# A change to a kernel

A Trainium2 kernel in Tile for eight cores. Each change is traced through the code before it is run; then its result is given, and at the end why.

## The inputs

From the reference program:

~~~python
kernel_name = 'mk_adaln_ffn_d1_seqx_r4_6d815f'
~~~

The reference program's inputs, by name, type and shape, before any split over the cores:

~~~text
x: bfloat16 [64, 64, 256]
cond_512: bfloat16 [64, 128]
L0_cond_down_project: bfloat16 [256, 64]
L0_cond_down_gamma: bfloat16 [128, 64]
L0_cond_down_beta: bfloat16 [128, 64]
L0_cond_up_project: bfloat16 [64, 256]
L0_cond_up_gamma: bfloat16 [128, 256]
L0_cond_up_beta: bfloat16 [128, 256]
L0_ffn_attn_norm_w: bfloat16 [256]
L0_ffn_ffn_norm_w: bfloat16 [256]
L0_ffn_qkv_w: bfloat16 [256, 1536]
L0_ffn_qkv_b: bfloat16 [1536]
L0_ffn_proj_w: bfloat16 [1024, 256]
L0_ffn_proj_b: bfloat16 [256]
L0_ffn_attn_sink: bfloat16 [16]
L0_ffn_gate_w: bfloat16 [256, 32]
L0_ffn_gate_b: bfloat16 [32]
L0_ffn_W_up: bfloat16 [32, 256, 512]
L0_ffn_W_down: bfloat16 [32, 256, 256]
~~~

## The kernel

This version passes the check below.

~~~python
import numpy as np
import concourse.bass as bass
from concourse import mybir
from concourse.libnrt import PhysicalAddress, get_dma_mask_from_physical, logical_to_physical_core_id
BF = mybir.dt.bfloat16
F16 = mybir.dt.float16
F32 = mybir.dt.float32
AF = mybir.ActivationFunctionType
ALU = mybir.AluOpType
AX = mybir.AxisListType
def input_shard_spec():
    ax = ("core_a", "core_b", "hbm")
    return {"x": (ax, None, None), "cond_512": (ax, None)}
def const_tables():
    pos = np.arange(64, dtype=np.float32) / 32.0
    inv = (1.0 / 150000.0 ** (np.arange(0, 64, 2, dtype=np.float32) / 64.0)).astype(np.float32)
    f = inv[:, None] * pos[None, :]
    cos = np.repeat(np.cos(f), 2, axis=0)
    sin = np.repeat(np.sin(f), 2, axis=0)
    cos = np.concatenate([cos, cos], 0)
    sin = np.concatenate([sin, sin], 0)
    rope = np.stack([cos, sin, cos / 8, sin / 8, sin / 8, -cos / 8], 1)
    ident = np.eye(128, dtype=np.float32)
    q = np.arange(128) % 64
    mask = np.where(np.arange(64)[None, :] > q[:, None], -1e30, 0.0).astype(np.float32)
    tri = (np.arange(128)[:, None] < np.arange(32)[None, :]).astype(np.float32)
    ev = np.arange(128, dtype=np.float32)[:, None]
    iota = np.broadcast_to(np.arange(128, dtype=np.float32)[None, :], (128, 128))
    return np.concatenate([ident, rope.reshape(128, 384), mask, tri, ev, iota], 1).astype(np.float32)
def bc(ap, axis, n):
    a = ap.unsqueeze(axis)
    shp = list(a.shape)
    shp[axis] = n
    return a.to_broadcast(shp)
def kernel(tc, ins, outs):
    nc = tc.nc
    E = 32
    x, cond = ins["x"], ins["cond_512"]
    L = {k[3:]: v for k, v in ins.items() if k.startswith("L0_")}
    import contextlib
    with contextlib.ExitStack() as st:
        wp = st.enter_context(tc.sbuf_pool(name="wp", bufs=1))
        bp = st.enter_context(tc.sbuf_pool(name="bp", bufs=1))
        sp = st.enter_context(tc.sbuf_pool(name="sp", bufs=2))
        pp = st.enter_context(tc.psum_pool(name="pp", bufs=3))
        cur = [0]
        nc.scalar.preload_act_table_set("natural_log_exp_and_others") if hasattr(nc.scalar, "preload_act_table_set") else nc.preload_act_table_set("natural_log_exp_and_others")
        def bank(dt=F32, shape=(128, 512), g=None):
            return pp.tile(list(shape), dt, name=f"bk{cur[0] if g is None else g}")
        def W(shape, dt, name):
            return wp.tile(list(shape), dt, name=name)
        ya = pp.tile([128, 4, 256], F32, name="ya", bufs=1)
        ones = W([128, 128], BF, "ones")
        nc.vector.memset(ones[:], 1.0)
        for _ in range(7):
            nc.tensor.matmul(ya[:, 0:2, :].rearrange("p i n -> p (i n)"), ones[:], bc(ones[:], 1, 4), start=True, stop=True, skip_group_check=True)
        x_sb = bp.tile([128, 4, 256], BF, name="x_sb")
        cond_sb = W([8, 128], BF, "cond_sb")
        ctab = W([128, 128], F32, "ctab")
        ctr = bp.tile([128, 609], F32, name="big")
        dgb = W([128, 2, 64], BF, "dgb")
        ugb = W([128, 2, 256], BF, "ugb")
        pd = W([128, 2, 64], BF, "pd")
        pu = W([128, 256], BF, "pu")
        wq = W([128, 2, 512], BF, "wq")
        wqs = bp.tile([128, 4096], BF, name="yT")
        wqv = wqs[:, 0:2048].rearrange("p (k n) -> p k n", k=2)
        qbv = W([1, 256], BF, "qbv")
        wo = W([128, 8, 256], BF, "wo")
        wg = W([128, 2, 32], BF, "wg")
        gb = W([1, 32], BF, "gb")
        wup = W([128, E, 2, 512], BF, "wup")
        wdn = W([128, E, 2, 256], BF, "wdn")
        tabs = nc.inline_tensor(const_tables(), name="ctabs")
        qkvb = L["ffn_qkv_b"]
        vr = W([24, 64], BF, "vr")
        nr = W([6, 128], BF, "nr")
        srow = W([1, 16], BF, "srow")
        nc.sync.dma_start(out=x_sb[:], in_=x[:, :, :].flatten().rearrange("(i p d) -> p i d", p=128, d=256))
        nc.scalar.dma_start(out=cond_sb[:], in_=cond[:, :])
        nc.sync.dma_start(out=ctab[:, 0:128], in_=tabs[:, 0:128])
        nc.sync.dma_start(out=ctr[:], in_=tabs[:, 128:737])
        nc.scalar.dma_start(out=dgb[:, 0, :], in_=L["cond_down_gamma"][:, :])
        nc.scalar.dma_start(out=dgb[:, 1, :], in_=L["cond_down_beta"][:, :])
        nc.scalar.dma_start(out=pd[:], in_=L["cond_down_project"][:, :].rearrange("(k p) h -> p k h", p=128))
        nc.sync.dma_start(out=ugb[:, 0, :], in_=L["cond_up_gamma"][:, :])
        nc.sync.dma_start(out=ugb[:, 1, :], in_=L["cond_up_beta"][:, :])
        nc.sync.dma_start(out=pu[0:64, :], in_=L["cond_up_project"][:, :])
        nc.sync.dma_start(out=pu[64:128, :], in_=L["cond_up_project"][:, :])
        nc.sync.dma_start(out=wqv, in_=L["ffn_qkv_w"][:, 0:1024].rearrange("(k p) n -> p k n", p=128))
        nc.sync.dma_start(out=wq[:], in_=L["ffn_qkv_w"][:, 1024:1536].rearrange("(k p) n -> p k n", p=128))
        nc.gpsimd.dma_start(out=nr[0:2, :], in_=L["ffn_attn_norm_w"][:].rearrange("(k p) -> k p", p=128))
        nc.gpsimd.dma_start(out=nr[2:4, :], in_=L["ffn_ffn_norm_w"][:].rearrange("(k p) -> k p", p=128))
        nc.gpsimd.dma_start(out=nr[4:6, :], in_=L["ffn_proj_b"][:].rearrange("(k p) -> k p", p=128))
        nc.gpsimd.dma_start(out=vr[:], in_=qkvb[:].rearrange("(r d) -> r d", d=64))
        nc.gpsimd.dma_start(out=srow[:], in_=L["ffn_attn_sink"][:].unsqueeze(0))
        nc.gpsimd.dma_start(out=qbv[:], in_=qkvb[1280:1536].unsqueeze(0))
        nc.gpsimd.dma_start(out=gb[:], in_=L["ffn_gate_b"][:].unsqueeze(0))
        wov = L["ffn_proj_w"][:, :].rearrange("(g h r d) n -> h d g r n", g=2, h=2, r=4)
        for hh in range(2):
            for g in range(2):
                nc.sync.dma_start(out=wo[hh * 64:hh * 64 + 64, g * 4:g * 4 + 4, :], in_=wov[hh][:, g])
        nc.sync.dma_start(out=wg[:], in_=L["ffn_gate_w"][:, :].rearrange("(k p) n -> p k n", p=128))
        for e in range(0, E, 4):
            nc.sync.dma_start(out=wup[:, e:e + 4].rearrange("p e k n -> p (e k) n"),
                              in_=L["ffn_W_up"][e:e + 4].rearrange("e (k p) n -> p (e k) n", p=128))
            nc.sync.dma_start(out=wdn[:, e:e + 4].rearrange("p e k n -> p (e k) n"),
                              in_=L["ffn_W_down"][e:e + 4].rearrange("e (k p) n -> p (e k) n", p=128))
        idb = W([128, 128], BF, "idb")
        idh = W([128, 128], F16, "idh")
        rope = W([128, 6, 64], F16, "rope")
        maskt = W([128, 64], BF, "maskt")
        nc.vector.tensor_copy(idb[:], ctab[:, 0:128])
        nc.gpsimd.tensor_copy(idh[:], ctab[:, 0:128])
        nc.gpsimd.tensor_copy(rope[:].rearrange("p a b -> p (a b)"), ctr[:, 0:384])
        nc.gpsimd.tensor_copy(maskt[:], ctr[:, 384:448])
        S0, S1, S2, N1, ST = 20, 17, 13, 76, 4
        SS = S1 + S2
        trib = W([32, 32], BF, "trib")
        nc.gpsimd.tensor_copy(trib[:], ctr[0:32, 448:480])
        iop = W([32, N1], F32, "iop")
        nc.gpsimd.tensor_scalar(iop[:], ctr[0:32, 481:481 + N1], 1.0, None, op0=ALU.add)
        evb = W([32, 1], BF, "evb")
        nc.gpsimd.tensor_copy(evb[:], ctr[0:32, 480:481])
        tvb = W([32, 4], BF, "tvb")
        for i in range(4):
            nc.gpsimd.memset(tvb[:, i:i + 1], float(i))
        onesf = W([128, 128], F32, "onesf")
        nc.vector.memset(onesf[:], 1.0)
        nhalf = W([128, 1], F32, "nhalf")
        nc.vector.memset(nhalf[:], -0.5)
        vrr = W([24, 64], BF, "vrr")
        v2_ = vr[:].rearrange("p (j t) -> p t j", t=2)
        r2_ = vrr[:].rearrange("p (j t) -> p t j", t=2)
        nc.gpsimd.tensor_scalar(r2_[:, 0], v2_[:, 1], -1.0, None, op0=ALU.mult)
        nc.gpsimd.tensor_copy(r2_[:, 1], v2_[:, 0])
        wkr = W([128, 2, 256], BF, "wkr")
        for k in range(2):
            src = wq[:, k, 0:256].rearrange("p (j t) -> p t j", t=2)
            dst = wkr[:, k, :].rearrange("p (j t) -> p t j", t=2)
            nc.gpsimd.tensor_scalar(dst[:, 0], src[:, 1], -1.0, None, op0=ALU.mult)
            nc.gpsimd.tensor_copy(dst[:, 1], src[:, 0])
        wqp = W([128, 2, 8, 128], BF, "wqp")
        condT = W([128, 8], BF, "condT")
        t = bank(BF, (128, 1024))
        nc.tensor.transpose(t[:, 0:8], cond_sb[:], idb[0:8, 0:8])
        nc.vector.tensor_copy(condT[:], t[:, 0:8])
        xT = W([128, 2, 512], BF, "xT")
        t = bank(BF, (128, 1024))
        for k in range(2):
            for i in range(4):
                nc.tensor.transpose(t[:, k * 512 + i * 128:k * 512 + i * 128 + 128], x_sb[:, i, k * 128:k * 128 + 128], idb[:])
        for k in range(2):
            nc.scalar.copy(xT[:, k, :], t[:, k * 512:k * 512 + 512])
        cdx = sp.tile([128, 8, 64], BF, name=f"ab{cur[0]}", bufs=2)
        nc.vector.tensor_copy(cdx[:], bc(condT[:], 2, 64))
        wd = sp.tile([128, 2, 8, 64], BF, name=f"pT{cur[0]}", bufs=1)
        dbb = sp.tile([128, 8, 64], BF, name=f"kt{cur[0]}", bufs=2)
        for hb in range(2):
            t = bank()
            t4 = t[:].rearrange("p (b two h) -> p b two h", b=4, two=2)
            for b in range(4):
                bb = hb * 4 + b
                nc.tensor.matmul(t[:, b * 128:b * 128 + 128], condT[:, bb:bb + 1].to_broadcast([128, 128]),
                                 dgb[:].rearrange("p a h -> p (a h)"), start=True, stop=True)
            nc.vector.tensor_tensor(wd[:, :, hb * 4:hb * 4 + 4, :], bc(pd[:], 2, 4), bc(t4[:, :, 0, :], 1, 2), op=ALU.mult)
            nc.scalar.copy(dbb[:, hb * 4:hb * 4 + 4, :], t4[:, :, 1, :])
        act = W([128, 4, 64], BF, "act")
        t = bank()
        for i in range(4):
            for par in range(2):
                b = 2 * i + par
                o = t[par * 64:par * 64 + 64, i * 64:i * 64 + 64]
                for n, lhs in enumerate([wd[:, 0, b, :], wd[:, 1, b, :], dbb[:, b, :], dbb[:, b, :]]):
                    nc.tensor.matmul(o, lhs, xT[:, n % 2, b * 64:b * 64 + 64], start=(n == 0), stop=(n == 3))
        nc.scalar.activation(act[:].rearrange("p i t -> p (i t)"), t[:, 0:256], AF.Relu)
        h0 = bp.tile([128, 2, 512], F32, name="h0")
        wu = sp.tile([128, 4, 256], BF, name="p20", bufs=1)
        ubb = sp.tile([128, 4, 256], BF, name="p21", bufs=1)
        for i in range(4):
            t = bank()
            nc.tensor.matmul(t[:], cdx[:, 2 * i:2 * i + 2, :].rearrange("p a h -> p (a h)"),
                             ugb[:].rearrange("p a h -> p (a h)"), start=True, stop=True)
            nc.vector.tensor_tensor(wu[:, i, :], pu[:], t[:, 0:256], op=ALU.mult)
            nc.scalar.copy(ubb[:, i, :], t[:, 256:512])
        for par in range(2):
            t = bank()
            t4 = t[:].rearrange("p (d i q) -> p d i q", d=2, i=4)
            ph = slice(par * 64, par * 64 + 64)
            for d in range(2):
                nc.tensor.matmul(t4[:, d], idb[:], xT[:, d, :].rearrange("p (i a q) -> p a i q", a=2, q=64)[:, par],
                                 start=(d == 0), stop=False, skip_group_check=True)
            for d in range(2):
                for i in range(4):
                    for lhs in (wu, ubb):
                        nc.tensor.matmul(t4[:, d, i, :], lhs[ph, i, d * 128:d * 128 + 128],
                                         act[ph, i, :], start=False, stop=True, skip_group_check=True)
            for d in range(2):
                o = h0[:, d, :].rearrange("p (i a q) -> p a i q", a=2, q=64)[:, par]
                if par == 0:
                    nc.scalar.copy(o, t4[:, d])
                else:
                    nc.vector.tensor_copy(o, t4[:, d])
        vec = W([128, 26], F32, "vec")
        t = bank(BF, (128, 1024))
        for hh in range(2):
            nc.tensor.transpose(t[hh * 64:hh * 64 + 64, 0:24], vr[:], idb[0:24, 0:24])
            nc.tensor.transpose(t[hh * 64:hh * 64 + 64, 24:48], vrr[:], idb[0:24, 0:24])
        nc.tensor.transpose(t[:, 48:54], nr[:], idb[0:6, 0:6])
        t2 = bank()
        for hh in range(2):
            nc.tensor.matmul(t2[hh * 64:hh * 64 + 64, 0:16], ones[0:1, 0:64], srow[:], start=True, stop=True)
        nc.tensor.matmul(t2[:, 16:48], ones[0:1, :], gb[:], start=True, stop=True)
        for hh in range(2):
            hs = slice(hh * 64, hh * 64 + 64)
            nc.vector.tensor_copy(vec[hs, 0:8].rearrange("p (g r) -> p g r", g=2),
                                  t[hs, 0:16].rearrange("p (g h r) -> p h g r", g=2, h=2)[:, hh])
            nc.vector.tensor_copy(vec[hs, 8:10], t[hs, 16 + hh:20:2])
            nc.vector.tensor_copy(vec[hs, 10:12], t[hs, 40 + hh:44:2])
            nc.vector.tensor_copy(vec[hs, 18:26].rearrange("p (g r) -> p g r", g=2),
                                  t2[hs, 0:16].rearrange("p (g h r) -> p h g r", g=2, h=2)[:, hh])
        nc.vector.tensor_copy(vec[:, 12:18], t[:, 48:54])
        gbb = W([128, 32], F32, "gbb")
        nc.vector.tensor_copy(gbb[:], t2[:, 16:48])
        qbf = vec[:, 0:8]
        kbf = [vec[:, 8:10], vec[:, 10:12]]
        nwf = vec[:, 12:16].rearrange("p (a k) -> p a k", a=2)
        pbf = vec[:, 16:18]
        sinkf = vec[:, 18:26]
        for k in range(2):
            for g in range(2):
                nc.vector.tensor_copy(wqp[:, k, g * 4:g * 4 + 4, :].rearrange("p r (h d) -> p r h d", h=2),
                                      wqv[:, k, g * 512:g * 512 + 512].rearrange("p (h r d) -> p r h d", h=2, r=4))
        wgs = W([128, 2, 32], F32, "wgs")
        for k in range(2):
            nc.gpsimd.tensor_scalar(wgs[:, k, :], wg[:, k, :], nwf[:, 1, k:k + 1], None, op0=ALU.mult)
        epsc = W([128, 1], F32, "epsc")
        nc.gpsimd.memset(epsc[:], 1e-5)
        rst = {}
        rtok = {}
        def rms_a(src, g, fast=True, tok=False, mid=None):
            cur[0] = g
            ts = slice(g * 256, g * 256 + 256)
            sq = sp.tile([128, 2, 256], BF, name=f"sq{g}", bufs=1)
            if False:
                nc.scalar.activation(sq[:], src[:, :, ts], AF.Square, scale=1.0 / 16)
            else:
                for k in range(2):
                    nc.scalar.activation(sq[:, k, :], src[:, k, ts], AF.Square, scale=1.0 / 16)
            t = bank()
            if fast:
                if tok:
                    for j in range(2):
                        for k in range(2):
                            nc.tensor.matmul(t[:, 256 + j:257 + j], sq[:, k, j * 128:j * 128 + 128], ones[:, 0:1], start=(k == 0), stop=(k == 1))
                    rs = rtok[g] = sp.tile([128, 2], F32, name=f"rs{g}", bufs=1)
                    nc.scalar.activation(rs[:], t[:, 256:258], AF.Ln, bias=epsc[:])
                    nc.scalar.activation(rs[:], rs[:], AF.Exp, scale=-0.5)
                    if mid:
                        mid()
                for k in range(2):
                    nc.tensor.matmul(t[:, 0:256], ones[:], sq[:, k, :], start=(k == 0), stop=(k == 1))
                rb = sp.tile([128, 256], F32, name=f"dg{g}", bufs=1)
                nc.scalar.activation(rb[:], t[:, 0:256], AF.Ln, bias=epsc[:])
                nc.scalar.activation(rb[:], rb[:], AF.Exp, scale=-0.5)
                rst[g] = rb
                return
            for j in range(2):
                for k in range(2):
                    nc.tensor.matmul(t[:, 256 + j:257 + j], sq[:, k, j * 128:j * 128 + 128], ones[:, 0:1], start=(k == 0), stop=(k == 1))
            rs = sp.tile([128, 2], F32, name=f"rs{g}", bufs=1)
            nc.vector.tensor_scalar(rs[:], t[:, 256:258], 1e-5, None, op0=ALU.add)
            nc.gpsimd.tensor_tensor(rs[:], rs[:], nhalf[:].to_broadcast([128, 2]), op=ALU.pow)
            rst[g] = rtok[g] = rs
        def rms_b(src, out, wsel, g, fast=True, eng=None, part=None):
            cur[0] = g
            ts = slice(g * 256, g * 256 + 256)
            if fast or part == 1:
                rb = rst[g]
            else:
                dg = sp.tile([128, 256], F32, name=f"dg{g}", bufs=1)
                for j in range(2):
                    nc.vector.tensor_scalar(dg[:, j * 128:j * 128 + 128], ctab[:, 0:128], rst[g][:, j:j + 1], None, op0=ALU.mult)
                rb = bank()
                for j in range(2):
                    nc.tensor.matmul(rb[:, j * 128:j * 128 + 128], onesf[:], dg[:, j * 128:j * 128 + 128], start=True, stop=True)
                rst[g] = rb
            if part == 0:
                return
            if eng is not None:
                for k in range(2):
                    eng.tensor_tensor(out[:, k, ts], xw[:, k, :], rb[:, 0:256], op=ALU.mult)
                return
            for k in range(2):
                nc.vector.scalar_tensor_tensor(out[:, k, ts], src[:, k, ts], nwf[:, wsel, k:k + 1], rb[:, 0:256], op0=ALU.mult, op1=ALU.mult)
        hT = bp.tile([128, 2, 512], F16, name="hT")
        h2 = bp.tile([128, 2, 512], F16, name="h2")
        v_sb = W([128, 4, 256], F16, "v_sb")
        kr = W([128, 2, 2, 512], F16, "kr")
        qr = bp.tile([128, 8, 2, 512], F16, name="big")
        yT = bp.tile([128, 4096], F16, name="yT")[:].rearrange("p (c t) -> p c t", c=8)
        x2 = h0
        kst, qst = {}, {}
        def k_mm(g, gp):
            cur[0] = g
            ts = slice(g * 256, g * 256 + 256)
            ab = sp.tile([128, 2, 256], F16, name=f"ab{g}", bufs=2)
            t = bank()
            for w in range(2):
                for k in range(2):
                    lhs = wq[:, k, gp * 128:gp * 128 + 128] if w == 0 else wkr[:, k, gp * 128:gp * 128 + 128]
                    nc.tensor.matmul(t[:, w * 256:w * 256 + 256], lhs, hT[:, k, ts], start=(k == 0), stop=(k == 1))
            for w in range(2):
                nc.scalar.activation(ab[:, w, :], t[:, w * 256:w * 256 + 256], AF.Identity, bias=kbf[w][:, gp:gp + 1])
            kst[g, gp] = ab
        def k_rope(g, gp):
            ts = slice(g * 256, g * 256 + 256)
            ab = kst[g, gp]
            for s in range(2):
                tt = sp.tile([128, 2, 256], F16, name=f"kt{g}", bufs=2)
                nc.vector.tensor_tensor(tt[:].rearrange("p w (b t) -> p w b t", b=4), ab[:].rearrange("p w (b t) -> p w b t", b=4),
                                        bc(rope[:, 2 + 2 * s:4 + 2 * s, :], 2, 4), op=ALU.mult)
                nc.vector.tensor_tensor(kr[:, gp, s, ts], tt[:, 0, :], tt[:, 1, :], op=ALU.add)
        def q_mm(g, c0):
            cur[0] = g
            ts = slice(g * 256, g * 256 + 256)
            t = bank()
            qa = qst[g, c0] = sp.tile([128, 2, 256], F16, name=f"qa{g}", bufs=2 + 2 * g)
            for c in (c0, c0 + 1):
                for k in range(2):
                    nc.tensor.matmul(t[:, (c - c0) * 256:(c - c0) * 256 + 256], wqp[:, k, c, :], hT[:, k, ts], start=(k == 0), stop=(k == 1))
            for c in (c0, c0 + 1):
                nc.scalar.activation(qa[:, c - c0, :], t[:, (c - c0) * 256:(c - c0) * 256 + 256], AF.Identity, bias=qbf[:, c:c + 1])
        def q_rope(g, c0):
            ts = slice(g * 256, g * 256 + 256)
            qa = qst[g, c0]
            for c in (c0, c0 + 1):
                nc.vector.tensor_tensor(qr[:, c, :, ts].rearrange("p s (b t) -> p s b t", b=4),
                                        bc(qa[:, c - c0, :].rearrange("p (b t) -> p b t", b=4), 1, 2),
                                        bc(rope[:, 0:2, :], 2, 4), op=ALU.mult)
        def vpart(g):
            cur[0] = g
            t = bank()
            for i in (2 * g, 2 * g + 1):
                o = t[:, (i % 2) * 256:(i % 2) * 256 + 256]
                for k in range(2):
                    nc.tensor.matmul(o, hT[:, k, i * 128:i * 128 + 128], wq[:, k, 256:512], start=(k == 0), stop=False)
                nc.tensor.matmul(o, ones[0:1, :], qbv[:], start=False, stop=True)
            nc.scalar.copy(v_sb[:, 2 * g:2 * g + 2, :], t[:].rearrange("p (i n) -> p i n", i=2))
        p2s = {}
        sst = {}
        def qk(b):
            cur[0] = b // 4
            if b % 2 == 0:
                p2s[b // 2] = sp.tile([128, 8, 2, 64], F16, name=f"p2{cur[0]}", bufs=1)
            S = bank(F32, (128, 8, 64))
            nc.tensor.matmul(S[:].rearrange("p c k -> p (c k)"), idb[:], bc(maskt[:], 1, 8), start=True, stop=False, skip_group_check=True)
            for c in range(8):
                for s in range(2):
                    for hh in range(2):
                        hs = slice(hh * 64, hh * 64 + 64)
                        nc.tensor.matmul(S[hs, c, :], qr[hs, c, s, b * 64:b * 64 + 64], kr[hs, c // 4, s, b * 64:b * 64 + 64],
                                         start=False, stop=True, skip_group_check=True)
            sst[b] = dict(S=S)
        def smax(*bs):
            for b in bs:
                cur[0] = b // 4
                mx = sst[b]["mx"] = sp.tile([128, 8], F32, name=f"mx{cur[0]}", bufs=3)
                nc.vector.tensor_reduce(mx[:], sst[b]["S"][:], axis=AX.X, op=ALU.max)
            for b in bs:
                cur[0] = b // 4
                mx = sst[b]["mx"]
                nc.vector.tensor_tensor(mx[:], mx[:], sinkf, op=ALU.max)
                es = sst[b]["es"] = sp.tile([128, 8], F32, name=f"es{cur[0]}", bufs=3)
                nc.gpsimd.tensor_tensor(es[:], sinkf, mx[:], op=ALU.subtract)
        def sexp(*bs):
            for b in bs:
                cur[0] = b // 4
                mx = sst[b]["mx"]
                dd = sp.tile([128, 512], F32, name=f"dd{cur[0]}", bufs=2)
                nc.vector.tensor_tensor(dd[:].rearrange("p (c k) -> p c k", c=8), sst[b]["S"][:], bc(mx[:], 2, 64), op=ALU.subtract)
                es = sst[b]["es"]
                pe = sst[b]["pe"] = sp.tile([128, 8, 64], F16, name=f"pe{cur[0]}", bufs=3 - cur[0])
                nc.scalar.activation(pe[:].rearrange("p c k -> p (c k)"), dd[:], AF.Exp)
                nc.scalar.activation(es[:], es[:], AF.Exp)
        def snorm(*bs, split=False):
            sms = []
            for b in bs:
                cur[0] = b // 4
                sm = sp.tile([128, 8], F32, name=f"sm{cur[0]}", bufs=2)
                nc.vector.tensor_reduce(sm[:], sst[b]["pe"][:], axis=AX.X, op=ALU.add)
                sms.append(sm)
            for b, sm in zip(bs, sms):
                nc.vector.tensor_tensor(sm[:], sm[:], sst[b]["es"][:], op=ALU.add)
            for b, sm in zip(bs, sms):
                nc.vector.reciprocal(sm[:], sm[:])
            for b, sm in zip(bs, sms):
                eng = nc.vector if split and b % 2 else nc.gpsimd
                eng.tensor_tensor(p2s[b // 2][:, :, b % 2, :], sst[b]["pe"][:], bc(sm[:], 2, 64), op=ALU.mult)
        pTs = {}
        def turnp(i):
            cur[0] = i // 2
            p2 = p2s[i]
            pT = pTs[i] = sp.tile([128, 8, 128], F16, name=f"pT{cur[0]}", bufs=1)
            t = bank(F16, (128, 1024))
            ts = (t, bank(F16, (128, 1024)) if i == 1 else t)
            for c in range(8):
                nc.tensor.transpose(ts[c // 4][:, c * 128:c * 128 + 128], p2[:, c].rearrange("p a k -> p (a k)"), idh[:])
            for gp in range(2):
                t = ts[gp]
                cp = nc.vector.tensor_copy if gp and i == 1 else nc.scalar.copy
                cp(pT[:, gp * 4:gp * 4 + 4].rearrange("p c t -> p (c t)"), t[:, gp * 512:gp * 512 + 512])
        def attend(i):
            cur[0] = i // 2
            pT = pTs[i]
            for par in range(2):
                yp = bank()
                y4 = yp[:].rearrange("p (g r q) -> p g r q", g=2, r=4)
                ps = slice(par * 64, par * 64 + 64)
                for gp in range(2):
                    for hh in range(2):
                        nc.tensor.matmul(y4[hh * 64:hh * 64 + 64, gp], v_sb[ps, i, (2 * gp + hh) * 64:(2 * gp + hh) * 64 + 64],
                                         pT[ps, gp * 4:gp * 4 + 4, hh * 64:hh * 64 + 64], start=True, stop=True, skip_group_check=True)
                b = 2 * i + par
                cp = nc.vector.tensor_copy if par and i == 1 else nc.scalar.copy
                cp(yT[:, :, b * 64:b * 64 + 64], yp[:].rearrange("p (c q) -> p c q", c=8))
        msk = W([128, 4, 32], BF, "msk")
        cw = W([128, 4, 32], BF, "cw")
        cT = W([32, 512], BF, "cT")
        acb = W([32, 4], BF, "acb")
        slot = W([32, 6], F32, "slot")
        sel0 = W([32, 2, S0], BF, "sel0")
        sel1 = W([32, 4, N1], BF, "sel1")
        CF = S0 + SS
        csel = W([128, CF + N1], F32, "csel")
        L1 = 2 * S0
        LF = L1 + 2 * SS
        LN = LF + 2 * N1
        lst = W([1, LN + 8], mybir.dt.int32, "lst")
        pst = {}
        def proj_mm(i, ds=(0, 1)):
            g = i // 2
            cur[0] = g
            if g not in pst:
                pst[g] = bank()
            t = pst[g]
            for d in ds:
                o = t[:, d * 256 + (i % 2) * 128:d * 256 + (i % 2) * 128 + 128]
                for c in range(8):
                    nc.tensor.matmul(o, wo[:, c, d * 128:d * 128 + 128], yT[:, c, i * 128:i * 128 + 128], start=(c == 0), stop=(c == 7))
        def proj_x2(g):
            ts = slice(g * 256, g * 256 + 256)
            t = pst[g]
            for d in range(2):
                nc.vector.scalar_tensor_tensor(x2[:, d, ts], t[:, d * 256:d * 256 + 256], pbf[:, d:d + 1], h0[:, d, ts], op0=ALU.add, op1=ALU.add)
        def residual(g):
            for i in (2 * g, 2 * g + 1):
                for d in range(2):
                    o = ya[:, i, d * 128:d * 128 + 128]
                    nc.tensor.matmul(o, x2[:, d, i * 128:i * 128 + 128], ctab[:, 0:128], start=(i % 2 == 0 and d == 0), stop=True, skip_group_check=True)
                    nc.tensor.matmul(o, xT[:, d, i * 128:i * 128 + 128], idb[:], start=False, stop=True, skip_group_check=True)
        gst = {}
        def gate_raw(g, js=(0, 1)):
            cur[0] = g
            if ("raw", g) not in gst:
                gst["raw", g] = bank()
            lg = gst["raw", g]
            for i in (2 * g + j for j in js):
                o = lg[:, (i % 2) * 32:(i % 2) * 32 + 32]
                for k in range(2):
                    nc.tensor.matmul(o, x2[:, k, i * 128:i * 128 + 128], wgs[:, k, :], start=(k == 0), stop=(k == 1))
        def gate_a(g, fill=None):
            cur[0] = g
            lg = gst["raw", g]
            lgs = sp.tile([128, 2, 32], F32, name=f"lgs{g}", bufs=1)
            m8 = sp.tile([128, 2, 8], F32, name=f"m8{g}", bufs=1)
            for j in range(2):
                nc.vector.scalar_tensor_tensor(lgs[:, j, :], lg[:, j * 32:j * 32 + 32], rtok[g][:, j:j + 1], gbb[:], op0=ALU.mult, op1=ALU.add)
            gi = slice(2 * g, 2 * g + 2)
            for j in range(2):
                nc.vector.max(m8[:, j, :], lgs[:, j, :])
            nc.vector.tensor_tensor(msk[:, gi, :], lgs[:], bc(m8[:, :, 3], 2, 32), op=ALU.is_ge)
            t = bank()
            for j in range(2):
                nc.tensor.matmul(t[0:32, j:j + 1], msk[:, 2 * g + j, :], ones[:, 0:1], start=True, stop=True)
            if fill:
                fill[0]()
            nc.vector.tensor_scalar(acb[:, gi], t[0:32, 0:2], 0.5, None, op0=ALU.is_ge)
            gd = sp.tile([128, 2, 32], F32, name=f"gd{g}", bufs=1)
            nc.vector.tensor_tensor(gd[:], lgs[:], bc(m8[:, :, 0], 2, 32), op=ALU.subtract)
            nc.scalar.activation(gd[:], gd[:], AF.Exp)
            gst[g] = gd
            if fill:
                fill[1]()
        def gate_b(g, fill=None):
            cur[0] = g
            gi = slice(2 * g, 2 * g + 2)
            rk = bank()
            a0, a1 = acb[:, 2 * g:2 * g + 1], acb[:, 2 * g + 1:2 * g + 2]
            nc.tensor.matmul(rk[0:32, 0:2], trib[:], acb[:, gi], start=True, stop=g == 1, skip_group_check=True)
            if g == 0:
                nc.tensor.matmul(rk[0:32, 1:2], ones[0:32, 0:32], a0, start=False, stop=True, skip_group_check=True)
                nc.tensor.matmul(rk[0:32, 2:3], ones[0:32, 0:32], a0, start=False, stop=True, skip_group_check=True)
                nc.tensor.matmul(rk[0:32, 2:3], ones[0:32, 0:32], a1, start=False, stop=True, skip_group_check=True)
                nc.vector.scalar_tensor_tensor(slot[:, 4:6], rk[0:32, 0:2], 1.0, acb[:, gi], op0=ALU.add, op1=ALU.mult)
                nc.vector.tensor_tensor(sel0[:], bc(iop[:, 0:S0], 1, 2), bc(slot[:, 4:6], 2, S0), op=ALU.is_equal)
                if fill:
                    fill()
                lists(sel0, [0, 1], 0, 0, S0)
                nc.vector.tensor_scalar(ov[:], rk[0:32, 2:3], -float(S0), 0.0, op0=ALU.add, op1=ALU.max)
                nc.gpsimd.tensor_scalar(slot[:, 0:2], slot[:, 4:6], -float(S0), None, op0=ALU.add)
                nc.gpsimd.tensor_scalar(ov[:], ov[:], 1.0, None, op0=ALU.add)
            else:
                nc.vector.scalar_tensor_tensor(slot[:, 2:3], rk[0:32, 0:1], ov[:], acb[:, 2:3], op0=ALU.add, op1=ALU.mult)
                nc.vector.scalar_tensor_tensor(slot[:, 3:4], rk[0:32, 1:2], 1.0, acb[:, 3:4], op0=ALU.add, op1=ALU.mult)
                nc.vector.tensor_tensor(sel1[:, 0:3, 0:S1], bc(iop[:, 0:S1], 1, 3), bc(slot[:, 0:3], 2, S1), op=ALU.is_equal)
                nc.vector.tensor_tensor(sel1[:, 3, 0:S2], iop[:, 0:S2], slot[:, 3:4].to_broadcast([32, S2]), op=ALU.is_equal)
                if fill:
                    fill()
                lists(sel1, range(3), L1, 0, S1, S2)
        def gate_c0(g):
            if ("gs", g) in gst:
                return
            gd = gst[g]
            nc.vector.tensor_tensor(gd[:], gd[:], msk[:, 2 * g:2 * g + 2, :], op=ALU.mult)
            gs = gst["gs", g] = sp.tile([128, 2], F32, name=f"gs{g}", bufs=1)
            nc.vector.tensor_reduce(gs[:], gd[:], axis=AX.X, op=ALU.add)
        def gate_c(g):
            cur[0] = g
            gi = slice(2 * g, 2 * g + 2)
            gd = gst[g]
            gate_c0(g)
            gs = gst["gs", g]
            nc.vector.reciprocal(gs[:], gs[:])
            nc.vector.tensor_tensor(cw[:, gi, :], gd[:], bc(gs[:], 2, 32), op=ALU.mult)
            t = bank(BF, (128, 1024))
            for j in range(2):
                nc.tensor.transpose(t[0:32, j * 128:j * 128 + 128], cw[:, 2 * g + j, :], idb[:])
            nc.vector.tensor_copy(cT[:, g * 256:g * 256 + 256], t[0:32, 0:256])
        def gate_d(g):
            cur[0] = g
            if g == 0:
                weights(sel0, [0, 1], 0, 0, S0)
            else:
                weights(sel1, range(3), S0, 0, S1, S2)
        ov = W([32, 1], F32, "ov")
        def lists(sel, tiles, base, lo, hi, more=0):
            m = hi - lo
            n = m + more
            t = bank()
            for q in range(2):
                for j, i in enumerate(tiles):
                    nc.tensor.matmul(t[0:1, q * n:q * n + m], evb[:] if q == 0 else tvb[:, i:i + 1], sel[:, i, lo:hi],
                                     start=(j == 0), stop=(j == len(tiles) - 1))
                if more:
                    nc.tensor.matmul(t[0:1, q * n + m:q * n + n], evb[:] if q == 0 else tvb[:, 3:4], sel[:, 3, 0:more], start=True, stop=True)
            nc.vector.tensor_copy(lst[:, base + 2 * lo:base + 2 * (lo + n)].rearrange("p (s q) -> p q s", q=2),
                                  t[0:1, 0:2 * n].rearrange("p (q s) -> p q s", q=2))
        def weights(sel, tiles, base, lo, hi, more=0):
            m = hi - lo
            n = m + more
            t = bank()
            for j, i in enumerate(tiles):
                nc.tensor.matmul(t[:, 0:m], cT[:, i * 128:i * 128 + 128], sel[:, i, lo:hi], start=(j == 0), stop=(j == len(tiles) - 1))
            if more:
                nc.tensor.matmul(t[:, m:n], cT[:, 384:512], sel[:, 3, 0:more], start=True, stop=True)
            nc.vector.tensor_scalar(csel[:, base + lo:base + lo + n], t[:, 0:n], 0.5, None, op0=ALU.mult)
        wupf = wup[:].rearrange("p e k n -> p e (k n)")
        wdnf = wdn[:].rearrange("p e k n -> p e (k n)")
        PE = mybir.EngineType.PE
        def mg():
            st_["r"] += 1
            return st_["r"] % 2 if "both" in st_ else 0
        def up_mm(ve, vt):
            ug = bank(g=mg())
            for k in range(2):
                nc.tensor.matmul(ug[:], h2[:, k, bass.ds(vt * 128, 128)], wupf[:, bass.ds(ve, 1), k * 512:k * 512 + 512].rearrange("p a n -> p (a n)"),
                                 start=(k == 0), stop=(k == 1))
            return ug
        def up(ve, vt, ccol, use_tanh, ug=None):
            if ug is None:
                ug = up_mm(ve, vt)
            if use_tanh:
                tu = sp.tile([128, 512], F32, name="dd0", bufs=2)
                nc.scalar.activation(tu[:, 0:256], ug[:, 256:512], AF.Tanh, scale=0.5)
                if use_tanh == 1:
                    nc.scalar.activation(tu[:, 256:512], ug[:, 0:256], AF.Copy, scale=ccol)
                return ug, tu
            sg = sp.tile([128, 256], BF, name="sg", bufs=2)
            nc.scalar.activation(sg[:], ug[:, 256:512], AF.Silu)
            return ug, sg
        def mix(ug, sg, ccol, use_tanh):
            hm = sp.tile([128, 256], BF, name="hm", bufs=3)
            if use_tanh:
                nc.vector.scalar_tensor_tensor(sg[:, 0:256], sg[:, 0:256], 1.0, ug[:, 256:512], op0=ALU.add, op1=ALU.mult)
                if use_tanh == 1:
                    nc.gpsimd.tensor_tensor(hm[:], sg[:, 0:256], sg[:, 256:512], op=ALU.mult)
                else:
                    nc.vector.scalar_tensor_tensor(hm[:], ug[:, 0:256], ccol, sg[:, 0:256], op0=ALU.mult, op1=ALU.mult)
            else:
                nc.vector.scalar_tensor_tensor(hm[:], ug[:, 0:256], ccol, sg[:], op0=ALU.mult, op1=ALU.mult)
            return hm
        def turn(hm):
            tp = bank(BF, (128, 1024), g=mg())
            for f in range(2):
                nc.tensor.transpose(tp[:, f * 128:f * 128 + 128], hm[:, f * 128:f * 128 + 128], idb[:])
            hT_ = sp.tile([128, 256], BF, name="hmT", bufs=3)
            nc.scalar.copy(hT_[:], tp[:, 0:256])
            return hT_
        def down(ve, vt, hT_):
            for f in range(2):
                nc.tensor.matmul(ya[:, bass.ds(vt, 1), :].rearrange("p a n -> p (a n)"), hT_[:, f * 128:f * 128 + 128],
                                 wdnf[:, bass.ds(ve, 1), f * 256:f * 256 + 256].rearrange("p a n -> p (a n)"),
                                 start=False, stop=True, skip_group_check=True)
        def load(a, n):
            v = nc.values_load_multi_w_load_instructions(lst[0:1, a:a + 2 * n] if isinstance(a, int) else lst[0:1, bass.ds(a, 2 * n)], engines=(PE,), min_val=0, max_val=E - 1,
                                                         skip_runtime_bounds_check_because="an index by construction")[1]
            return [(v[2 * j], nc.s_assert_within(v[2 * j + 1], 0, 3, skip_runtime_bounds_check_because="an index by construction")) for j in range(n)]
        st_ = dict(vals=[], ug={}, hm={}, ht={}, s=0, r=0, pre={})
        NT = S0 + SS
        def form(j):
            return 1 if j < 7 else 2
        def moe(n):
            for _ in range(n):
                s = st_["s"]
                vals, ug, hm, ht = st_["vals"], st_["ug"], st_["hm"], st_["ht"]
                if s < S0 and s % 5 == 0 and s:
                    vals += load(2 * s, 5)
                elif S0 <= s < NT and (s - S0) % 6 == 0:
                    vals += load(L1 + 2 * (s - S0), 6)
                dp = lambda j: 3 if j < S0 + ST else 2
                for j in sorted(hm):
                    if j + dp(j) <= s:
                        ht[j] = turn(hm.pop(j))
                if s < NT:
                    ug[s] = up(*vals[s], csel[:, s:s + 1], form(s), st_["pre"].pop(s, None))
                if 1 <= s < NT + 1:
                    hm[s - 1] = mix(*ug.pop(s - 1), csel[:, s - 1:s], form(s - 1))
                for j in sorted(ht):
                    if j + dp(j) + 1 <= s:
                        down(*vals[j], ht.pop(j))
                st_["s"] += 1
        def warm(n):
            for _ in range(n):
                nc.tensor.matmul(ya[:, 0:2, :].rearrange("p i n -> p (i n)"), idb[:], bc(idb[:], 1, 4), start=True, stop=True, skip_group_check=True)
        def fill(n):
            t = bank(g=1)
            for _ in range(n):
                nc.tensor.matmul(t[:], idb[:], bc(idb[:], 1, 4), start=True, stop=True, skip_group_check=True)
        order = st.enter_context(contextlib.ExitStack())
        order.enter_context(tc.manual_schedule())
        rms_a(h0, 0)
        warm(2)
        rms_b(h0, hT, 0, 0)
        k_mm(0, 0)
        q_mm(0, 0)
        k_mm(0, 1)
        q_mm(0, 2)
        k_rope(0, 0)
        q_rope(0, 0)
        rms_a(h0, 1)
        k_rope(0, 1)
        q_rope(0, 2)
        q_mm(0, 4)
        q_mm(0, 6)
        rms_b(h0, hT, 0, 1)
        q_rope(0, 4)
        q_rope(0, 6)
        vpart(0)
        warm(2)
        qk(0)
        qk(1)
        k_mm(1, 0)
        k_mm(1, 1)
        smax(0, 1)
        sexp(0, 1)
        qk(2)
        q_mm(1, 0)
        qk(3)
        smax(2, 3)
        q_mm(1, 2)
        q_mm(1, 4)
        snorm(0, 1)
        q_mm(1, 6)
        vpart(1)
        sexp(2, 3)
        warm(5)
        snorm(2, 3, split=True)
        turnp(0)
        k_rope(1, 0)
        warm(4)
        attend(0)
        warm(1)
        turnp(1)
        k_rope(1, 1)
        proj_mm(0, (0,))
        attend(1)
        q_rope(1, 0)
        q_rope(1, 2)
        proj_mm(0, (1,))
        proj_mm(1)
        proj_x2(0)
        gate_raw(0, (0,))
        xw = sp.tile([128, 2, 256], F32, name="pT0", bufs=1)
        for k in range(2):
            nc.gpsimd.tensor_scalar(xw[:, k, :], x2[:, k, 0:256], nwf[:, 1, k:k + 1], None, op0=ALU.mult)
        rms_a(x2, 0, tok=True, mid=lambda: gate_raw(0, (1,)))
        q_rope(1, 4)
        warm(3)
        gate_a(0)
        nc.scalar.preload_act_table_set("exp_and_others") if hasattr(nc.scalar, "preload_act_table_set") else nc.preload_act_table_set("exp_and_others")
        rms_b(x2, h2, 1, 0, eng=nc.gpsimd)
        gate_b(0, lambda: (warm(1), gate_c0(0)))
        warm(1)
        st_["vals"] += load(0, 1)
        st_["pre"][0] = up_mm(*st_["vals"][0])
        gate_c(0)
        st_["vals"] += load(2, 4)
        q_rope(1, 6)
        qk(4)
        gate_d(0)
        smax(4)
        moe(1)
        qk(5)
        sexp(4)
        moe(1)
        smax(5)
        qk(6)
        sexp(5)
        residual(0)
        moe(1)
        smax(6)
        snorm(4, 5, split=True)
        moe(1)
        qk(7)
        sexp(6)
        moe(1)
        smax(7)
        turnp(2)
        moe(1)
        sexp(7)
        attend(2)
        moe(1)
        snorm(6, 7, split=True)
        moe(1)
        proj_mm(2)
        moe(1)
        turnp(3)
        moe(1)
        attend(3)
        moe(2)
        proj_mm(3)
        proj_x2(1)
        gate_raw(1)
        rms_a(x2, 1, False)
        residual(1)
        moe(1)
        gate_a(1, (lambda: rms_b(x2, h2, 1, 1, False, part=0), lambda: rms_b(x2, h2, 1, 1, False, part=1)))
        fill(2)
        moe(1)
        gate_b(1, lambda: gate_c0(1))
        fill(1)
        moe(1)
        fill(1)
        gate_c(1)
        moe(1)
        gate_d(1)
        st_["both"] = True
        every = bp.tile([128, 7 * 1024], BF, name="big")
        parts = (every[:, 0:7 * 768].rearrange("p (r i d) -> p r i d", r=7, i=3), every[:, 7 * 768:7 * 1024].rearrange("p (r i d) -> p r i d", r=7, i=1))
        ob = bp.tile([128, 4, 256], BF, name="x_sb")
        out_v = outs[0][:, :, :].flatten().rearrange("(r i p d) -> p r i d", r=8, i=4, p=128)
        cc = st.enter_context(tc.collective(replica_groups=[list(range(8))], shared_outs=[every[:]], sems=2))
        def send(c, tiles):
            n = len(tiles)
            t0 = tiles[0]
            for arm in tc.SwitchCoreId([mybir.EngineType.Pool, mybir.EngineType.SP], n=128):
                r = arm.logical % 8
                root = arm.logical - r
                def phys(q):
                    return logical_to_physical_core_id(root + q, arm.node_id_4)
                def mask(q):
                    return get_dma_mask_from_physical(phys(q), phys(0))
                if r:
                    pa = PhysicalAddress.from_phys(phys(0), node_id=arm.node_id_4)
                    cc.remote_dma(parts[c][:, r - 1].rearrange("p i d -> p (i d)"), ob[:, t0:t0 + n, :].rearrange("p i d -> p (i d)"),
                                  remote_sem=cc.sems[c], pid=pa.pnc, routing_id=pa.rid, dma_engine_mask=mask(r))
                else:
                    if c == 0:
                        cc.wait_entry_barrier(synchronizes=[every[:]])
                    cc.wait_inc(cc.sems[c], sum(bin(mask(q)).count("1") for q in range(1, 8)), acquire=[parts[c]])
                    nc.sync.dma_start(out=out_v[:, 0, t0:t0 + n], in_=ob[:, t0:t0 + n, :])
                    for i in range(n):
                        nc.sync.dma_start(out=out_v[:, 1:8, t0 + i], in_=parts[c][:, :, i])
        def rest(count, first, tiles, cap):
            with tc.If(count > first):
                k = len(tiles)
                a = tiles[0]
                nc.vector.tensor_tensor(sel1[:, a:a + k, first:cap], bc(iop[:, first:cap], 1, k), bc(slot[:, a:a + k], 2, cap - first), op=ALU.is_equal)
                lists(sel1, tiles, LF, first, cap)
                weights(sel1, tiles, CF, first, cap)
                with tc.For_i(first, count, 1) as s:
                    ve, vt = load(s * 2 + LF, 1)[0]
                    c1 = csel[:, bass.ds(s + CF, 1)]
                    down(ve, vt, turn(mix(*up(ve, vt, c1, 2), c1, 2)))
        moe(S0 + 1 - st_["s"])
        t = bank()
        for i in range(3):
            nc.tensor.matmul(t[0:1, 0:1], acb[:, i:i + 1], ones[0:32, 0:1], start=(i == 0), stop=(i == 2))
        nc.tensor.matmul(t[0:1, 1:2], acb[:, 3:4], ones[0:32, 0:1], start=True, stop=True)
        nc.vector.tensor_scalar(lst[:, LN:LN + 1], t[0:1, 0:1], -float(S0), 0.0, op0=ALU.add, op1=ALU.max)
        nc.vector.tensor_copy(lst[:, LN + 1:LN + 2], t[0:1, 1:2])
        moe(3)
        n012, n3 = (nc.values_load(lst[0:1, LN + j:LN + j + 1], min_val=0, max_val=m, skip_runtime_bounds_check_because="a count of flags") for j, m in ((0, N1), (1, 32)))
        moe(S0 + S1 + 3 - st_["s"])
        rest(n012, S1, [0, 1, 2], N1)
        nc.vector.tensor_copy(ob[:, 0, :], ya[:, 0, :])
        moe(1)
        nc.vector.tensor_copy(ob[:, 1, :], ya[:, 1, :])
        moe(1)
        nc.vector.tensor_copy(ob[:, 2, :], ya[:, 2, :])
        send(0, [0, 1, 2])
        moe(NT + 3 - st_["s"])
        rest(n3, S2, [3], 32)
        nc.vector.tensor_copy(ob[:, 3, 0:128], ya[:, 3, 0:128])
        nc.scalar.copy(ob[:, 3, 128:256], ya[:, 3, 128:256])
        send(1, [3])
        order.close()
~~~

## The check

Each version is built for the chip and then run in the instruction-level simulator with its race detector on. The run must end, and the outputs must be finite and agree with the reference within bounds. A version can fail by a data race, a semaphore race, a deadlock, NaN or inf, wrong values, a read of memory that it has not written, or a refusal by the build. The simulator fills memory that was never written with NaN and refuses most reads of bytes that still belong to an earlier tile. Tile gives a tile its slot at its first write; tiles of one tag take their slots in the order in which the code first writes them, while other ready work may be reordered; a deadlock over slots is found when the kernel is built.

## Change 1, to the kernel above

~~~diff
--- before.py
+++ after.py
@@ -628,7 +628,7 @@
                     vals += load(2 * s, 5)
                 elif S0 <= s < NT and (s - S0) % 6 == 0:
                     vals += load(L1 + 2 * (s - S0), 6)
-                dp = lambda j: 3 if j < S0 + ST else 2
+                dp = lambda j: 3
                 for j in sorted(hm):
                     if j + dp(j) <= s:
                         ht[j] = turn(hm.pop(j))
@@ -812,7 +812,7 @@
         nc.vector.tensor_copy(lst[:, LN + 1:LN + 2], t[0:1, 1:2])
         moe(3)
         n012, n3 = (nc.values_load(lst[0:1, LN + j:LN + j + 1], min_val=0, max_val=m, skip_runtime_bounds_check_because="a count of flags") for j, m in ((0, N1), (1, 32)))
-        moe(S0 + S1 + 3 - st_["s"])
+        moe(S0 + S1 + 4 - st_["s"])
         rest(n012, S1, [0, 1, 2], N1)
         nc.vector.tensor_copy(ob[:, 0, :], ya[:, 0, :])
         moe(1)
@@ -820,7 +820,7 @@
         moe(1)
         nc.vector.tensor_copy(ob[:, 2, :], ya[:, 2, :])
         send(0, [0, 1, 2])
-        moe(NT + 3 - st_["s"])
+        moe(NT + 4 - st_["s"])
         rest(n3, S2, [3], 32)
         nc.vector.tensor_copy(ob[:, 3, 0:128], ya[:, 3, 0:128])
         nc.scalar.copy(ob[:, 3, 128:256], ya[:, 3, 128:256])
~~~

### Trace

1. The diff, hunk by hunk:
 - `dp = lambda j: 3` alters the lag of `turn` and `down` for j = 24..49 only, since j < 24 already had 3. It touches tags `hm` (3 slots), `hmT` (3), `bk0`/`bk1` (3 banks each), and the PE values in `vals`.
 - `moe(S0 + S1 + 4 - st_["s"])` runs one more step before `rest(n012, ...)`.
 - `moe(NT + 4 - st_["s"])` ends the loop at s = 54 instead of 53.

2. Are all downs issued before each copy of `ya`? Here S0 = 20, S1 = 17, S2 = 13, NT = 50. Entry j is turned at step j+3 and goes down at j+4. The second hunk leaves `st_["s"]` = 41, so steps 0..40 have run. Entry 36, the last of tiles 0..2, goes down at step 40. The two `moe(1)` calls bring s to 43, and the last call runs 54-43 = 11 steps, 43..53. Entry 49 is mixed at s = 50 (`1 <= s < NT + 1`), turned at 52 and goes down at 53. Nothing is lost or left in `ht`.

3. Can an entry from 37 on still write tile 0 after `ob[:, 0, :]` is copied? An unused slot has an all-zero selection column, so `lists` gives expert 0, tile 0, and `weights` gives csel 0. Its down adds zero to `ya[:, 0]`. Real entries there carry tile 3 from `tvb[:, 3:4]`. The copied value is right either way, and Tile orders the dynamic write against the copy.

4. Does `hm` overflow its three slots? At step s the order is `turn` of s-3, `up` of s, `mix` of s-1. At s = 30: hm[27] is turned, hm[28] stays, hm[29] is written. Two are live across a step, and the new write takes a third slot after hm[27]'s transpose was issued. At the old switch, s = 26, hm[23] and hm[24] were both turned; now only hm[23] is, leaving hm[24] and the new hm[25]. No cycle of waits appears.

5. Does `rest` find room in the middle of the pipeline? After step 40, hm[38] and hm[39] are live (one more than before), along with ht[37], ug[40] and its `dd0` tile. `rest` writes one `hm` in its loop body: slots in use become three of three. The slot it takes was hm[37]'s, whose transpose was issued at step 40, before the If. After the If, step 41 turns hm[38] before mixing hm[40], so that write has a slot too. `hmT` holds ht[37] plus one of three. `dd0` holds the tile of 40 plus one of two; the tile of 39 was consumed by the mix at step 40. This closes with no spare slot in `hm`, yet no write waits on a later reader.

6. Do the PSUM tags change? In the `both` phase a steady step calls `mg()` twice, for `turn` and then `up`, so each kind stays on one tag. The former double turn at s = 26 swapped the tags; now they do not swap there. An `up` tag has at most ug[s-1] and ug[s] live, two of three banks. Turn banks are released by `nc.scalar.copy`. In `rest` the two `bank()` calls, one `up` and one `turn` meet at most ug[40]. Past s = 49 the steps of `moe` allocate banks only for turns. No PSUM tile is shared in a new way, so the PSUM collision rule of the Trainium skill meets no new pair outside Tile's tracking.

7. Do PE registers run out, since values live one step longer? At s = 26 the passing code already held entries 22..25 plus 26..31, ten pairs, with `n012` and `n3` loaded. Now s = 32 holds 28..31 plus 32..37, also ten; s = 38 and s = 44 likewise. At `rest`, downs through 36 are done and loads reach 43: 37..43, seven pairs, as before (formerly steps 0..39 also had downs through 36). The peak is the same count.

8. Are indices and operands sound? `load` fires at 20, 26, 32, 38 and 44; the last covers entries 44..49. `vals[j]` and `csel[:, j]` exist for all j < 50, and `ug.pop(49)` at s = 50 has its entry. No instruction has a new operand shape, dtype or engine. Tile draws every cross-engine wait afresh from these accesses, so no hand-counted semaphore depends on the step count; `send` counts only mask bits.

9. Weighing: both drain limits were raised exactly by the added lag, and the first-phase depth already ran with lag 3. The riskiest access is the `hm` write in `rest` with hm[38] and hm[39] pending; `if j + dp(j) <= s:` at step 40 had already turned hm[37], which frees the third slot. The forecast is a pass, with residual doubt about slot handling around the If.

Verdict before the run: it passes the check (chance of passing: 92 in 100).

### Result

The version deadlocked.

~~~text
concourse.bass_interp.DeadlockException: Deadlock detected!
Tile bk1_2115 (needed by I-2113, BassTileConditionalBlock from kernel.py::796) is waiting for a slot of tag 'bk1' (without tag= or offset=, a tile's tag is its name) of pool 'pp' (bufs=3); only 1 of that tag's slots is held (by bk1_2103), but this control-flow block can't start until as many are free as its body uses.
If the tiles on a line above must be live at the same time, raise bufs= for their tag or give some of them another tag.
Core 0, ins I-2160, InstTensorCopy from kernel.py::817 deadlocked waiting for instruction I-2159, InstMatmult from kernel.py::612 to complete in instruction I-2160
Core 0, ins I-2160, InstTensorCopy from kernel.py::817 deadlocked waiting for instruction I-2113, BassTileConditionalBlock from kernel.py::796 to start in instruction I-2160
Core 0, ins I-2162, InstMatmult from kernel.py::606 deadlocked waiting for instruction I-2146, InstMatmult from kernel.py::577 to start in instruction I-2162
Core 0, ins I-2162, InstMatmult from kernel.py::606 deadlocked waiting for instruction I-2113, BassTileConditionalBlock from kernel.py::796 to start in instruction I-2162
Core 0, ins I-2163, InstMatmult from kernel.py::606 deadlocked waiting for instruction I-2162, InstMatmult from kernel.py::606 to start in instruction I-2163
Core 0, ins I-2163, InstMatmult from kernel.py::606 deadlocked waiting for instruction I-2146, InstMatmult from kernel.py::577 to start in instruction I-2163
Core 0, ins I-2165, InstTensorCopy from kernel.py::608 deadlocked waiting for instruction I-2163, InstMatmult from kernel.py::606 to complete in instruction I-2165
Core 0, ins I-2165, InstTensorCopy from kernel.py::608 deadlocked waiting for instruction I-2162, InstMatmult from kernel.py::606 to complete in instruction I-2165
Core 0, ins I-2165, InstTensorCopy from kernel.py::608 deadlocked waiting for instruction I-2113, BassTileConditionalBlock from kernel.py::796 to start in instruction I-2165
[cut]
~~~

## Trying a fix

The first `rest` `If` cannot start: tag `bk1` has three banks and one is held by `bk1_2103`. `cur[0]` is 1, so the body's `lists` and `weights` each take `bk1`; of its `up` and `turn`, one more does. All three must be free. With `dp` always 3, `up` of entry s is call 2s-1 of `mg()`, odd, so `ug[40]` sits on `bk1`. Its reader, `mix` of step 41, follows the `If`. The old double turn at s = 26 made that call 2s and kept the pending `ug[39]` on `bk0`; `dp = lambda j: 3` removed it. Step 6 noted the lost swap but not the block's need. A repair must put steady ups on `bk0`. Flipping the parity in `mg` does so and keeps the lag. The message is cut; the printed waits lead back to this block.

~~~diff
--- before.py
+++ after.py
@@ -571,5 +571,5 @@
         def mg():
             st_["r"] += 1
-            return st_["r"] % 2 if "both" in st_ else 0
+            return (st_["r"] + 1) % 2 if "both" in st_ else 0
         def up_mm(ve, vt):
             ug = bank(g=mg())
~~~

After step 40 the count is 79, so `ug[40]` is on `bk0`. The body's `up` takes `bk1` and its `turn` takes `bk0`: three free `bk1` banks are needed and none is held, while `bk0` has one held and one needed. The last `rest` has no pending `ug`. The new risk is steps 16 to 25, whose tags now swap, but two ups fit in `bk0`. The full `hm` tag, two held and one needed, leaves some doubt. Chance of passing: 91 in 100.

The patched version passed the check.

The run confirms that the parity flip removes the deadlock; the patched version was not run on a chip. It cures the fault for the check: no order is added, and the lag of three is kept. "A repair must put steady ups on `bk0`" is too strong: by count, moving the `lists` and `weights` banks of `rest` to `bk0` would also serve, one `bk1` bank then standing beside `ug[40]`.

## Why change 1 failed

The message states the rule that decides the case: a control-flow block starts only when as many slots of a tag are free as its body uses. The `1` in that body comes from `gate_d(1)`, the last call to set it. The kernel before the change also needed all of `bufs=3` there; only the parity of `st_["r"]` at the block, 40 ups and 38 turns, protected it.

On a chip. The build stops while the instructions are being ordered, so no program exists and nothing reaches a chip.

The trace in hindsight. Step 6 went wrong. It saw that the double turn at s = 26 "swapped the tags; now they do not swap there", then closed with "In `rest` the two `bank()` calls, one `up` and one `turn` meet at most ug[40]". It never sorted those banks by tag, and took a small total to be enough.

The printed lines showed the answer: `cur[0] = g` in `gate_d`, `name=f"bk{cur[0] if g is None else g}"`, and `return st_["r"] % 2 if "both" in st_ else 0`. Counting 41 ups and 38 turns gives 79, which is odd.

Step 9 therefore named the wrong tag as riskiest. Step 5's `hm` count holds: the patched version passes with `bufs=3` on that tag. The counts in steps 2, 4 and 7 stand.

To carry over. When a change shifts how many pipeline steps or turns precede a Tile `If`, recompute any alternating tag counter there. For each tag, add the tiles whose readers come after the block to the slots that the body uses, at most one for each tile that it takes, and compare with `bufs`.
